# A change to a kernel

A Trainium2 kernel in raw Bass. Each change is traced through the code before it is run; then its result is given, and at the end why.

## The inputs

From the reference program:

~~~python
kernel_name = 'mk_cond_resid_d2_seqx_r4_aac9f7'
~~~

The reference program's inputs, by name, type and shape:

~~~text
x: float32 [8, 512, 256]
cond_256: float32 [8, 64]
L0_cond_Wqkv: float32 [768, 256]
L0_cond_bqkv: float32 [768]
L0_cond_Wout: float32 [256, 256]
L0_cond_bout: float32 [256]
L0_cond_Wc1: float32 [256, 320]
L0_cond_bc1: float32 [256]
L0_cond_Wc2: float32 [16, 256]
L0_cond_bc2: float32 [16]
L0_cond_We1: float32 [256, 64]
L0_cond_be1: float32 [256]
L0_cond_We2: float32 [256, 256]
L0_cond_be2: float32 [256]
L0_cond_ln_g: float32 [256]
L0_cond_ln_b: float32 [256]
L1_cond_rms_w: float32 [256]
L1_cond_wg_W: float32 [256, 8]
L1_cond_wg_b: float32 [8]
L1_cond_gg_W: float32 [64, 8]
L1_cond_gg_b: float32 [8]
L1_cond_W1: float32 [8, 256, 512]
L1_cond_b1: float32 [8, 512]
L1_cond_W2: float32 [8, 512, 512]
L1_cond_b2: float32 [8, 512]
L1_cond_W3: float32 [8, 512, 256]
L1_cond_b3: float32 [8, 256]
~~~

## The kernel

This version passes the check below. Parts that the changes do not touch are left out, as marked.

~~~python
import math
from contextlib import ExitStack
import numpy as np
import concourse.bass as bass
from concourse import mybir
P = 128
B, S, E = 8, 512, 256
H, HD = 16, 16
CD = 64
NX, M = 8, 512
T = B * S
ET = E // P
TT = S // P
G = 4
NG = H // G
HW = 32
SUM = HD
# ... lines 18 to 29 left out
TS = 256
TILES_MAX = 2 * T // TS + NX - 1
CAP = T + TS
ROW = E + 16
VW = E + HD
CW, DEST = E, E + NX
PADS = (S + TS) // P
WEIGHTS = (ET + M // P) * M + M // P * E
LAYERS = {"w1": (0, M), "w2": (ET * M, M), "w3": ((ET + M // P) * M, E)}
HALF = WEIGHTS // 2
QUARTER = WEIGHTS // 4
WSCALE = 16.0
MT = M // P
SUB = TS // P
# ... lines 44 to 50 left out
I32 = mybir.dt.int32
# ... lines 52 to 66 left out
PACKS = {
    "small": ("bq", "bk", "be1", "bc1", "rms_w", "boc", "wg", "gate_b", "bc2", "wc2", "ident", "count", "dest", "tri", "upto",
              "b1", "b2"),
    "cond": ("cT", "we1", "wc1c", "gg"),
    "norm": ("be2", "ln_g", "ln_b"),
    "coh": ("wc1x", "wv"),
    "field": ("woT", "we2"),
}
def packed():
    inside = {n for names in PACKS.values() for n in names}
    shapes = {n: s for n, s in SHAPES.items() if n not in inside}
    for name, names in PACKS.items():
        shapes[name] = [SHAPES[names[0]][0], sum(math.prod(SHAPES[n][1:]) for n in names)]
# ... lines 80 to 87 stand in the diff
        def sb(name, shape, dt=F32):
            return ctx.enter_context(nc.sbuf_tensor(name, shape, dt))
        banks = [ctx.enter_context(nc.psum_tensor(f"bank{i}", [P, 512], F32)) for i in range(8)]
        xs = nc.dram_tensor("xs", [NX * CAP + TS, ROW], F32).ap()
        parts_dram = nc.dram_tensor("parts_dram", [2, 2 * E, S], F16).ap()
        model(nc, ctx, dram, sb, banks, xs, parts_dram, out)
def shaped(flat, shape):
    names = "abcd"[:len(shape) - 1]
    sizes = dict(zip(names[1:], shape[2:]))
    return flat if len(names) == 1 else flat.rearrange(f"p ({' '.join(names)}) -> p {' '.join(names)}", **sizes)
def carve(flat, at, shape):
    size = int(np.prod(shape[1:]))
    return shaped(flat[0:shape[0], at:at + size], shape)
def after(engine, semaphore, count):
    if not (isinstance(count, int) and count == 0):
        engine.wait_ge(semaphore, count)
SHIFTS_AT = {14: (0, 1), 2: (1, 0), 6: (2, 0), 10: (3, 0)}
PLAN = {
# ... lines 106 to 116 left out
    11: [("at", 0, 0)],
    12: [("pj", 1, 2), ("count", 0, -1)],
    13: [("ot", 2, 0), ("pj", 3, 2)],
# ... lines 120 to 126 stand in the diff
LEAD = 6
FIRST, LAST = -28, B * SLOTS
FINAL = (B - 1) * SLOTS
# ... lines 130 to 134 left out
PROJECTIONS = (0, 2, 1, 3)
# ... lines 136 to 153 left out
    order = [t for s in range(FIRST, LAST) for t in shift_task(s) + tasks(s)]
# ... lines 155 to 163 left out
def model(nc, ctx, dram, sb, banks, xs, parts_dram, out):
    def sem(name):
        return ctx.enter_context(nc.semaphore(name))
    arena = sb("arena", [P, NX, 2, WEIGHTS], F16)
    def room(first, last):
        return arena[:, first:last, :, :].rearrange("p r c n -> p (r c n)")
    raw = sb("raw", [P, 2, HALF])
# ... lines 171 to 182 stand in the diff
    parts = carve(second, 0, [P, 2, 2 * ET, S])
    x_high, x_low = carve(second, 4 * ET * S, [P, 2, ET, S]), carve(second, 6 * ET * S, [P, 2, ET, S])
    q, k = (arena[:, 2:4, c, :].rearrange("p r (i n) -> p r i n", n=S) for c in range(2))
    pr = carve(room(4, 6).bitcast(F32), 0, [P, TT, G, S])
    sixth, seventh = room(6, 7).bitcast(F32), room(7, 8).bitcast(F32)
    v, att = carve(sixth, 0, [P, 2, TT, H + 1, SUM + 1]), carve(sixth, 2 * TT * (H + 1) * (SUM + 1), [P, TT, E])
    fv, attT = carve(seventh, 0, [P, TT, E]), carve(seventh, TT * E, [P, ET, S])
    xr = carve(seventh, TT * E + ET * S, [P, TT, E + NX])
    raw_words = raw[:, :, :].rearrange("p r n -> p (r n)")
    high, low, at = {}, {}, 0
# ... lines 193 to 196 left out
    lg = carve(raw_words, at // 2, [B, S])
    owned = [carve(raw_words, at // 2 + S, [P, EARLY, NX]), carve(raw_words, 0, [P, TILES_MAX + 2, 2 * NX])]
    product_of = [carve(raw_words, at // 2 + S + EARLY * NX, [P, EARLY, NX]),
                  carve(raw_words, 2 * NX * (TILES_MAX + 2), [P, TILES_MAX + 2, 2 * NX])]
    early = hh[0][:, :, :, :].rearrange("p r m n -> p (r m n)").bitcast(F32)
    crep = early[0:CD, :].rearrange("c (b p) -> c b p", p=P)
    vhalf = early[:, 0:2 * E].rearrange("p (t h d) -> p t h d", t=2, d=HD)
# ... lines 204 to 225 stand in the diff
            at += math.prod(SHAPES[n][1:])
    wgr = sb("wgr", [P, ET, NX])
    gbias = sb("gbias", [P, B, NX])
    cbias = sb("cbias", [P, ET, B])
    e1 = sb("e1", [P, ET, B])
    fpT = sb("fpT", [P, ET, B])
    st = sb("st", [B, 8])
    fa = sb("fa", [P, TT, B])
# ... lines 234 to 237 left out
    coh = sb("coh", [P, 2, TT, H])
# ... lines 239 to 247 left out
        sb(n, [P, TT]) for n in ("best_logit", "total", "inverse", "first_key", "second_key"))
# ... lines 249 to 253 left out
    NO = TILES_MAX + 2
    icount = sb("icount", [P, NX], I32)
# ... lines 256 to 258 left out
    order = sb("order", [P, NX], I32)
    used, number, wide = sb("used", [P, NO]), sb("number", [P, NO]), sb("wide", [P, NO])
    tables = [{n: sb(f"{n}{c}", [P, size], I32) for n in ("expert", "rank", "row")} for c, size in enumerate((EARLY, NO))]
    def entry(name, i):
# ... lines 263 to 269 stand in the diff
    fp_set = sem("fp_set")
    x_hi, x_lo = sem("x_hi"), sem("x_lo")
    parts_high, parts_done = sem("parts_high"), sem("parts_done")
    parts_out, stack_in = sem("parts_out"), sem("stack_in")
    lower_out, lower_in = sem("lower_out"), sem("lower_in")
    a_ready, a_read, b_ready, b_read = sem("a_ready"), sem("a_read"), sem("b_ready"), sem("b_read")
    mx_split, shift_in = sem("mx_split"), sem("shift_in")
    slots_free, out_copied = sem("slots_free"), sem("out_copied")
    misc_ready, misc_read = [sem("ready0"), sem("ready1")], [sem("read0"), sem("read1")]
    z_ready, ez_ready, coh_set = sem("z_ready"), sem("ez_ready"), sem("coh_set")
    fv_set, faded, xr_ready = sem("fv_set"), sem("faded"), sem("xr_ready")
    gates_kept = sem("gates_kept")
    squares, logit_link, logits_set, gate_exp = sem("squares"), sem("logit_link"), sem("logits_set"), sem("gate_exp")
    best_set, hot_set, row_link, picked_set = sem("best_set"), sem("hot_set"), sem("row_link"), sem("picked_set")
    v_set, vhalf_set, vpart_set = sem("v_set"), sem("vhalf_set"), sem("vpart_set")
    marked, placed, scattered = sem("marked"), sem("placed"), sem("scattered")
    slot_set = sem("slot_set")
    rows_kept, ends_set, filled = sem("rows_kept"), sem("ends_set"), sem("filled")
    link = sem("link")
    raw_in = [sem("raw_half0"), sem("raw_half1")]
    tile_in, tile_turned, tile_hi, tile_lo = sem("tile_in"), sem("tile_turned"), sem("tile_hi"), sem("tile_lo")
    made = [sem(f"layer{i}") for i in range(3)]
# ... lines 292 to 298 stand in the diff
    early_set, late_set = sem("early_set"), sem("late_set")
    a_bank, b_bank, pv_bank, misc = banks[0:3], banks[3:5], banks[5], banks[6:8]
    layer, t_bank, y_bank = [banks[1:3], banks[3:5]], banks[0], banks[5]
    bias = [w["b1"], w["b2"]]
    block = ctx.enter_context(nc.Block())
    def turns(engine, body):
# ... lines 305 to 307 left out
        with engine.Fori(0, (TILES_MAX - UNROLLED) // 2) as pair:
# ... lines 309 to 317 left out
        side, no = USES[t]
        engine.wait_ge(misc_read[side], no + 1)
    @block.sync
    def _(sp):
        def load(names, done):
            for n in names:
                sp.dma_start(w[n][tuple(slice(None) for _ in w[n].shape)], dram[n]).then_inc(done, 16)
        def load_x(b):
            sp.dma_start(xT[:, :, :], dram["xT"][:, :, b * S:(b + 1) * S]).then_inc(x_in, 16)
        def write_parts(n, b):
            i, done = PROJECTIONS[n], lower_out if b == 0 and n < 2 else parts_out
# ... lines 329 to 332 left out
            for c in range(2):
                sp.dma_start(parts_dram[c][i * P:(i + 1) * P, :], parts[:, c, i, :]).then_inc(done, 16)
# ... lines 335 to 345 left out
        def read_stack(b, j, pairs, done):
            for half in range(2):
                r = slice(half * ROW_HALF + j * HD, half * ROW_HALF + (j + 1) * HD)
                for stack, c, first in ((q, Q_PARTS[j], 0), (k, K_PARTS[j], E)):
                    here = parts_dram[c][first:first + E, :].rearrange("(i two d) n -> two d i n", two=2, d=HD)
                    sp.dma_start(stack[r, b % 2, pairs, :], here[half][:, pairs, :]).then_inc(done, 16)
# ... lines 352 to 451 left out
        for par in range(2):
# ... lines 453 to 457 left out
    def _(pool):
# ... lines 459 to 476 left out
        def field_values(b):
# ... lines 478 to 480 left out
            nc.gpsimd.tensor_tensor(fv[:, :, :], vsum[:, None, :].to_broadcast([P, TT, E]),
                                    fa[:, :, b:b + 1].to_broadcast([P, TT, E]), ALU.mult).then_inc(fv_set, 1)
        def bias_values(i, b):
            evicted(pool, ("v", i, b))
            pool.wait_ge(boc_set, 3)
            if i == 0 and b == 0:
                pool.wait_ge(third_in, 16 * len(THIRD_LOADS))
            here = v[:, b % 2, i, :, 0:HD]
            nc.gpsimd.tensor_tensor(here, here, bvx[:, :].rearrange("p (h d) -> p h d", d=HD), ALU.add).then_inc(v_set, 1)
        def sum_values(b):
# ... lines 491 to 495 left out
            nc.gpsimd.tensor_tensor(vpart[:, :].rearrange("p (h d) -> p h d", d=HD), vhalf[:, 0, :, :], vhalf[:, 1, :, :],
                                    ALU.add).then_inc(vpart_set, 1)
        def scale_logits(b):
            n = 3 * b
            pool.wait_ge(squares, TT * (b + 1))
            nc.gpsimd.tensor_scalar(ms[:, :], ssq[:, :], 1.0 / E, 1e-6, ALU.mult, ALU.add).then_inc(logit_link, 1)
# ... lines 502 to 508 left out
            nc.gpsimd.tensor_tensor(logit[:, :, :], logit[:, :, :], gbias[:, b:b + 1, :].to_broadcast([P, TT, NX]),
                                    ALU.add).then_inc(logits_set, 1)
        def lower_logits(b):
            pool.wait_ge(best_set, b + 1)
            nc.gpsimd.tensor_tensor(logit[:, :, :], logit[:, :, :], best_logit[:, :, None].to_broadcast([P, TT, NX]),
                                    ALU.subtract).then_inc(logits_set, 1)
        def mark(b):
            pool.wait_ge(hot_set, b + 1)
            nc.gpsimd.tensor_tensor(both[:, :, :], hot[:, 0, :, :], hot[:, 1, :, :], ALU.add).then_inc(marked, 1)
# ... lines 518 to 528 left out
        def keep_gate_inputs(b):
            pool.wait_ge(xr_in, 16 * (b + 1))
            pool.wait_ge(third_in, 16 * len(THIRD_LOADS))
            pool.wait_ge(v_set, TT * (b + 1))
            nc.gpsimd.tensor_copy(xr[:, :, E:E + NX], v[:, b % 2, :, H, 0:NX]).then_inc(gates_kept, 1)
        def add_out_bias(i):
            nc.gpsimd.tensor_tensor(xr[:, i, 0:E], xr[:, i, 0:E], w["bo"][:, :], ALU.add).then_inc(xr_ready, 1)
# ... lines 536 to 539 left out
            pool.wait_ge(row_link, 2 * b + 2)
        def scatter(first, last):
            for n in range(first, last):
                i, t = divmod(n, TT)
                pool.indirect_dma_start(out=xs, out_offset=bass.IndirectOffsetOnAxis(ap=slot[:, i, t:t + 1], axis=0),
                                        in_=rows[:, t, :], in_offset=None).then_inc(scattered, 16)
# ... lines 546 to 559 stand in the diff
        nc.gpsimd.memset(ssq[:, :], 0.0).then_inc(cleared, 1)
        nc.gpsimd.memset(ones16[:, :], 1.0).then_inc(cleared, 1)
        nc.gpsimd.memset(power[:, :], -0.5).then_inc(cleared, 1)
        nc.gpsimd.memset(bvx[:, E + NX:VW], 0.0).then_inc(cleared, 1)
        nc.gpsimd.memset(high["wv"][:, :, E + NX:VW], 0.0).then_inc(cleared, 1)
        nc.gpsimd.memset(low["wv"][:, :, E + NX:VW], 0.0).then_inc(cleared, 1)
        pool.wait_ge(second_in, 16 * len(SECOND_LOADS))
# ... lines 567 to 569 left out
        for s in range(FIRST, LAST):
            b, at = s // SLOTS, s % SLOTS
            if at == 1 and 0 <= b < B:
                evicted(pool, ("coh", 0, b))
                nc.gpsimd.tensor_scalar(z[:, :, :], z[:, :, :], -88.0, None, ALU.max).then_inc(z_ready, 1)
            if at == 2:
                if 0 <= b - 1 < B:
                    fade(1, b - 1)
                if 0 <= b < B:
                    pool.wait_ge(ez_ready, b + 1)
                    nc.gpsimd.tensor_scalar(coh[:, b % 2, :, :], ez[:, :, :], 1e-8 / KEEP, (1.0 + 1e-8) / KEEP,
                                            ALU.mult, ALU.add).then_inc(coh_set, 1)
# ... lines 582 to 588 stand in the diff
            if at == 8:
                if 0 <= b - 1 < B:
                    scale_logits(b - 1)
                if 0 <= b < B:
# ... lines 593 to 619 left out
        take_hidden(0, 0, 0)
        def body(i, par, nth):
            now = i if isinstance(i, int) else None
            take_hidden(0, i + 1, 1 - par)
            if now == 1:
                fade(1, B - 1)
            elif now == 5:
                lower_logits(B - 1)
            take_hidden(1, i, par)
            if now == 1:
                pool.wait_ge(rows_kept, 16 * (SNAPSHOT + 1))
# ... lines 631 to 637 stand in the diff
                mark(B - 1)
            elif now == 7:
                weigh_rows(B - 1)
# ... lines 641 to 646 left out
            elif now == 10:
                scatter(4, 6)
            elif now == 11:
# ... lines 650 to 657 stand in the diff
        def a_tile(s, n):
            h = s // TT % NG * G + head_of(n, True)
            at, par, no = s % TT, s // SLOTS % 2, s * G + n
# ... lines 661 to 666 left out
            r = slice(h % 2 * ROW_HALF, h % 2 * ROW_HALF + STACK)
            nc.tensor.matmul(a_bank[no % A_RING][:, :], q[r, par, h // 2, at * P:(at + 1) * P], k[r, par, h // 2, :],
                             start=True, stop=True).then_inc(a_ready, 1)
        def b_tile(s, n):
            h = s // TT % NG * G + n
            at, par, no = s % TT, s // SLOTS % 2, s * G + n
# ... lines 673 to 679 left out
        def pv(s):
            g, jt, par = s // TT % NG, s % TT, s // SLOTS % 2
# ... lines 682 to 684 left out
            if s % SLOTS == 0:
                pe.wait_ge(cleared, 11)
                pe.wait_ge(bank_cleared, 1)
                pe.wait_ge(v_set, TT * (s // SLOTS + 1))
            for h in range(G):
                last = nc.tensor.matmul(pv_bank[HW * h:HW * h + SUM + 1, :], v[:, par, jt, g * G + h, :], pr[:, jt, h, :],
                                        start=(jt == 0), stop=(jt == TT - 1), tile_position=(0, HW * h))
            last.then_inc(slots_free, 1)
        def inputs_ready(t):
            what, i, b = t
            if what in ("pj", "c1", "v"):
                pe.wait_ge(x_lo, b + 1)
# ... lines 697 to 699 left out
            if what in ("pj", "c1", "v"):
                pe.wait_ge(w_low, 1 + SPLIT.index("wc1x" if what == "c1" else "wv" if what == "v" else
                                                  "wq" if i < ET else "wk"))
# ... lines 703 to 711 stand in the diff
            elif what == "field":
                evicted(pe, ("fpT", 0, 0))
                pe.wait_ge(third_in, 16 * len(THIRD_LOADS))
            elif what == "fa":
                pe.wait_ge(field_set, 1)
            elif what == "coh":
                evicted(pe, ("c1", 0, b))
                evicted(pe, ("c1", 1, b))
                pe.wait_ge(third_in, 16 * len(THIRD_LOADS))
# ... lines 721 to 729 left out
            elif what == "op":
# ... lines 731 to 733 left out
                pe.wait_ge(third_in, 16 * len(THIRD_LOADS))
# ... lines 735 to 737 left out
        def thirds(out_ap, wh, wl, xh, xl, first, last, swap):
            for n, (wp, xp) in enumerate(((wh, xh), (wl, xh), (wh, xl))):
                a, c = (xp, wp) if swap else (wp, xp)
                done = nc.tensor.matmul(out_ap, a, c, start=(first and n == 0), stop=(last and n == 2),
                                        skip_group_check=True)
            return done
        def turned(m, src):
            for t in range(TT):
                last = nc.tensor.transpose(m[:, t * P:(t + 1) * P], src(t), w["ident"][:, :])
            return last
        def product(t):
# ... lines 749 to 753 left out
            if what in ("pj", "c1"):
                n = "wc1x" if what == "c1" else "wq" if i < ET else "wk"
                f = slice(i % ET * P, (i % ET + 1) * P)
                for e in range(ET):
                    last = thirds(m[:, :], high[n][:, e, f], low[n][:, e, f], x_high[:, b % 2, e, :], x_low[:, b % 2, e, :],
                                  e == 0, e == ET - 1, False)
            elif what == "v":
                r = slice(i * P, (i + 1) * P)
                for e in range(ET):
                    last = thirds(m[:, 0:VW], high["wv"][:, e, :], low["wv"][:, e, :], x_high[:, b % 2, e, r],
                                  x_low[:, b % 2, e, r], e == 0, e == ET - 1, True)
            elif what == "cond":
                for f in range(ET):
                    nc.tensor.matmul(m[:, f * B:(f + 1) * B], w["we1"][:, f * P:(f + 1) * P], w["cT"][:, :],
                                     start=(f == 0), stop=True, skip_group_check=True)
                    last = nc.tensor.matmul(m[:, (ET + f) * B:(ET + f + 1) * B], w["wc1c"][:, f * P:(f + 1) * P],
                                            w["cT"][:, :], start=False, stop=True, skip_group_check=True)
            elif what == "wog":
# ... lines 772 to 775 left out
                for e in range(ET):
                    last = nc.tensor.matmul(m[:, ET * NX:(ET + 1) * NX], bocr[:, e, :], wgr[:, e, :],
                                            start=False, stop=(e == ET - 1), skip_group_check=True)
            elif what == "gg":
                for c in range(B):
                    last = nc.tensor.matmul(m[:, c * NX:(c + 1) * NX], crep[:, c, :], w["gg"][:, :],
                                            start=(c == 0), stop=True, skip_group_check=True)
            elif what == "fp":
                for e in range(ET):
                    last = nc.tensor.matmul(m[0:B, 0:E], e1[:, e, :], w["we2"][:, e, :], start=(e == 0), stop=(e == ET - 1))
            elif what == "fpT":
                for e in range(ET):
                    last = nc.tensor.transpose(m[:, e * B:(e + 1) * B], fp[:, e * P:(e + 1) * P], w["ident"][0:B, 0:B])
            elif what == "field":
                for e in range(ET):
                    last = nc.tensor.matmul(m[0:B, :], fpT[:, e, :], w["pe"][:, e, :], start=(e == 0), stop=(e == ET - 1))
            elif what == "fa":
                for t2 in range(TT):
                    last = nc.tensor.transpose(m[:, t2 * B:(t2 + 1) * B], lg[:, t2 * P:(t2 + 1) * P], w["ident"][0:B, 0:B])
            elif what == "coh":
                for t2 in range(TT):
                    for e in range(ET):
                        last = nc.tensor.matmul(m[:, t2 * H:(t2 + 1) * H], hT[:, e, t2 * P:(t2 + 1) * P],
                                                w["wc2"][:, e, :], start=(t2 == 0 and e == 0), stop=(e == ET - 1),
                                                skip_group_check=True)
            elif what == "vs":
                last = nc.tensor.matmul(m[:, 0:E], ones[:, :], vpart[:, :], start=True, stop=True)
            elif what == "mt":
                turned_shift = m[0:G, 0:S // 2].bitcast(F16)
                for t2 in range(TT):
                    last = nc.tensor.transpose(turned_shift[:, t2 * P:(t2 + 1) * P], mxp[:, i % 2, t2, :], ident[:, :])
            elif what == "ot":
                last = turned(m, lambda t2: oT[:, t2 * P:(t2 + 1) * P])
            elif what == "at":
                last = turned(m, lambda t2: att[:, t2, i * P:(i + 1) * P])
            elif what == "op":
                for e in range(ET):
                    last = nc.tensor.matmul(m[:, 0:E + NX], attT[:, e, i * P:(i + 1) * P], wox[:, e, :],
                                            start=(e == 0), stop=(e == ET - 1))
            elif what == "count":
                marks = both[:, :, :].rearrange("p t e -> p (t e)")
                nc.tensor.matmul(m[:, 0:TT * NX], tri16[:, :], marks, start=True, stop=True, skip_group_check=True)
                for t2 in range(1, TT + 1):
                    last = nc.tensor.matmul(m[:, t2 * NX:(TT + 1) * NX], ones16[:, :], marks[:, 0:(TT + 1 - t2) * NX],
                                            start=False, stop=(t2 == TT), skip_group_check=True)
            last.then_inc(misc_ready[side], 1)
        def turn(i):
            pe.wait_ge(tile_in, (i + 1) * 16)
            after(pe, tile_lo, i)
            for e in range(ET):
                for s in range(SUB):
                    last = nc.tensor.transpose(t_bank[:, (e * SUB + s) * P:(e * SUB + s + 1) * P],
                                               x_tile[:, s, e * P:(e + 1) * P], w["ident"][:, :])
            last.then_inc(tile_turned, 1)
        def weights(name, part, e, k, cols):
            first, width = LAYERS[name]
            at = first + k * width + cols.start
            return arena[:, bass.ds(e, 1), part, at:at + cols.stop - cols.start].rearrange("p a n -> p (a n)")
        def hidden(which, i, par, e):
# ... lines 835 to 839 left out
            for m in range(MT):
                if m % 2 == 0 and not (isinstance(i, int) and i == 0):
                    pe.wait_ge(full_set[which], (i - 1) * MT + m + 2)
                out = layer[which][m // 2][:, m % 2 * TS:(m % 2 + 1) * TS]
                c = slice(m * P, (m + 1) * P)
                for k in range(K):
                    if which == 1 and m == 0:
                        pe.wait_ge(lo[0], i * MT + k + 1)
                    ah, al = (xh[:, k, :], xl[:, k, :]) if which == 0 else (hh[0][:, par, k, :], hl[0][:, par, k, :])
                    for n, (a, part) in enumerate(((ah, 0), (ah, 1), (al, 0))):
                        last = nc.tensor.matmul(out, weights(name, part, e, k, c), a,
                                                start=(k == 0 and n == 0),
                                                stop=(k == K - 1 and n == 2), skip_group_check=True)
                last.then_inc(made[which], 1)
        def final(i, par, e):
            after(pe, y_made, i)
            for s in range(SUB):
                r = slice(s * P, (s + 1) * P)
                for k in range(MT):
                    if s == 0:
                        pe.wait_ge(lo[1], i * MT + k + 1)
                    ah, al = hh[1][:, par, k, r], hl[1][:, par, k, r]
                    for n, (a, part) in enumerate(((ah, 0), (ah, 1), (al, 0))):
                        last = nc.tensor.matmul(y_bank[:, s * E:(s + 1) * E], a,
# ... lines 864 to 866 left out
            last.then_inc(made[2], 1)
# ... lines 868 to 892 left out
        def body(i, par, nth):
            now = i if isinstance(i, int) else None
            next_rank = rank_of(i + 1)
            if now is not None and i + 1 < NX:
# ... lines 897 to 903 stand in the diff
            if now == 1:
# ... lines 905 to 911 stand in the diff
        final(TILES_MAX - 1, (TILES_MAX - 1) % 2, rank_of(TILES_MAX - 1))
    @block.scalar
    def _(act):
# ... lines 915 to 918 left out
        def split_weights(n):
            act.wait_ge(*((first_in, 16 * len(FIRST_LOADS)) if n in FIRST_LOADS else (third_in, 16 * len(THIRD_LOADS))))
            nc.scalar.activation(high[n][:, :, 0:E], w[n][:, :, :], ACT.Copy, scale=PSCALE).then_inc(w_high, 1)
        def split_x(b):
# ... lines 923 to 926 left out
            nc.scalar.activation(x_high[:, b % 2, :, :], xT[:, :, :], ACT.Copy).then_inc(x_hi, 1)
        def take(t):
            what, i, b = t
            if what == "pj":
                m, done = ready(t)
                if b == 0:
                    act.wait_ge(second_in, 16 * len(SECOND_LOADS))
                after(act, parts_done, 4 * b)
                nc.scalar.activation(full[:, i, :], m[:, :], ACT.Identity, scale=1.0 / PSCALE,
                                     bias=w["bq" if i < ET else "bk"][:, i % ET:i % ET + 1]).then_inc(done, 1)
            elif what == "c1":
                m, done = ready(t)
                nc.scalar.activation(hT[:, i, :], m[:, :], ACT.Tanh, scale=1.0 / PSCALE,
                                     bias=cbias[:, i, b:b + 1]).then_inc(done, 1)
            elif what == "v":
                m, done = ready(t)
# ... lines 943 to 945 left out
                nc.scalar.activation(v[:, b % 2, i, :, 0:HD], m[:, 0:VW].rearrange("p (h d) -> p h d", d=HD), ACT.Copy,
                                     scale=1.0 / PSCALE).then_inc(done, 1)
            elif what == "at":
                m, done = ready(t)
                nc.scalar.activation(attT[:, i, :], m[:, :], ACT.Copy).then_inc(done, 1)
            elif what == "cond":
                m, done = ready(t)
                for f in range(ET):
                    nc.scalar.activation(e1[:, f, :], m[:, f * B:(f + 1) * B], ACT.Relu, bias=w["be1"][:, f:f + 1])
                for f in range(ET):
                    last = nc.scalar.activation(cbias[:, f, :], m[:, (ET + f) * B:(ET + f + 1) * B], ACT.Identity,
                                                bias=w["bc1"][:, f:f + 1])
                last.then_inc(done, 1)
            elif what == "field":
                m, done = ready(t)
                act.wait_ge(max_set, 1)
                nc.scalar.activation(lg[:, :], m[0:B, :], ACT.Exp, bias=st[:, 5:6], accum_out=st[:, 6:7]).then_inc(done, 1)
        def copy_out(s):
# ... lines 964 to 968 left out
            nc.scalar.activation(oT[:, :], pv_bank[:, :], ACT.Copy).then_inc(out_copied, 1)
# ... lines 970 to 979 left out
        def weigh(b):
            act.wait_ge(logits_set, 2 * b + 2)
            nc.scalar.activation(gate[:, :, :], logit[:, :, :], ACT.Exp).then_inc(gate_exp, 1)
        def split_quarter(rank, c):
            act.wait_ge(raw_in[c // 2], 16 * (rank + 1))
            if (rank, c) == (0, 0):
                act.wait_ge(parts_out, written_before(B))
                act.wait_ge(x_lo, B)
# ... lines 988 to 990 left out
            nc.scalar.activation(arena[:, rank, 0, c * QUARTER:(c + 1) * QUARTER], raw_quarter(c), ACT.Copy, scale=WSCALE)\
                .then_inc(split_hi, 1)
        def take_turned(i):
            act.wait_ge(tile_turned, i + 1)
            after(act, made[0], i * MT)
            nc.scalar.activation(xh[:, :, :].rearrange("p e n -> p (e n)"), t_bank[:, :], ACT.Copy).then_inc(tile_hi, 1)
        def take_hidden(which, i, par, splits=None):
# ... lines 998 to 1015 stand in the diff
                split_weights("wc1x")
                split_weights("wv")
            if scored(s):
# ... lines 1019 to 1023 left out
            if at == 10 and 0 <= b - 1 < B:
                weigh(b - 1)
# ... lines 1026 to 1037 left out
            elif s == FINAL + 15:
                take_hidden(0, 0, 0)
# ... lines 1040 to 1043 left out
        def body(i, par, nth):
            r, now = split_rank(i), i if isinstance(i, int) else None
            take_hidden(0, i + 1, 1 - par, r)
            take_turned(i + 2)
            if now == 2:
                take(("at", 1, B - 1))
# ... lines 1050 to 1058 stand in the diff
        V = nc.vector
        n_link = [0]
        def chain(ins):
# ... lines 1062 to 1079 left out
        def take(t):
            what, i, b = t
            side, no = USES[t]
            m, done = misc[side], misc_read[side]
# ... lines 1084 to 1086 left out
            if what == "wog":
                V.tensor_copy(wox[:, :, E:E + NX], m[:, 0:ET * NX].rearrange("p (f e) -> p f e", f=ET))
                V.tensor_copy(bvx[:, E:E + NX], m[:, ET * NX:(ET + 1) * NX]).then_inc(done, 1)
                dve.wait_ge(done, no + 1)
                V.memset(sq[:, 1:2], 0.0).then_inc(boc_set, 1)
            elif what == "gg":
# ... lines 1093 to 1095 left out
                V.tensor_tensor(gb, gb, w["gate_b"][:, 1:2, :].to_broadcast([P, B, NX]), ALU.add).then_inc(done, 1)
                dve.wait_ge(done, no + 1)
            elif what == "fp":
                chain(V.tensor_tensor(fp[:, :], m[0:B, 0:E], w["be2"][:, :], ALU.add))
                chain(V.reduce_sum(st[:, 0:1], fp[:, :], axis=X))
                V.tensor_scalar(st[:, 1:2], st[:, 0:1], 1.0 / E, None, ALU.mult).then_inc(done, 1)
                dve.wait_ge(done, no + 1)
# ... lines 1103 to 1110 left out
                V.tensor_tensor(fp[:, :], fp[:, :], w["ln_b"][:, :], ALU.add).then_inc(fp_set, 1)
            elif what == "fpT":
                V.tensor_copy(fpT[:, :, :], m[:, 0:ET * B].rearrange("p (k b) -> p k b", k=ET)).then_inc(done, 1)
            elif what == "field":
                V.tensor_reduce(st[:, 5:6], m[0:B, :], X, ALU.max, negate=True).then_inc(max_set, 1)
                dve.wait_ge(done, no + 1)
# ... lines 1117 to 1198 left out
        def early_table(step):
# ... lines 1200 to 1228 left out
            elif step == 6:
# ... lines 1230 to 1232 left out
                V.scalar_tensor_tensor(tables[0]["row"][:, :], w["count"][:, 0:n], float(TS), number[:, 0:n],
                                       ALU.mult, ALU.subtract).then_inc(early_set, 1)
        def late_table(step):
# ... lines 1236 to 1256 left out
            elif step == 4:
# ... lines 1258 to 1260 left out
                chain(V.scalar_tensor_tensor(number[:, :], number[:, :], float(-NX * CAP), used[:, :], ALU.add, ALU.mult))
                V.tensor_scalar(tables[1]["row"][:, :], number[:, :], float(NX * CAP), None, ALU.add).then_inc(late_set, 1)
        def split_weights(n):
            dve.wait_ge(w_high, SPLIT.index(n) + 1)
            V.scalar_tensor_tensor(low[n][:, :, 0:E], w[n][:, :, :], PSCALE, high[n][:, :, 0:E], ALU.mult, ALU.subtract)\
                .then_inc(w_low, 1)
        def take_turned(i):
            dve.wait_ge(tile_hi, i + 1)
            nc.vector.tensor_tensor(xl[:, :, :].rearrange("p e n -> p (e n)"), t_bank[:, :],
                                    xh[:, :, :].rearrange("p e n -> p (e n)"), ALU.subtract).then_inc(tile_lo, 1)
        def take_hidden(which, i, par, splits=None):
            for m in range(MT):
# ... lines 1273 to 1295 stand in the diff
            elif (rank, c) == (1, 0):
                side, no = USES["c1", 1, B - 1]
                dve.wait_ge(misc_ready[side], no + 1)
# ... lines 1299 to 1304 left out
            elif (rank, c) == (6, 0):
                evicted_at = USES["at", 1, B - 1]
                dve.wait_ge(misc_ready[evicted_at[0]], evicted_at[1] + 1)
# ... lines 1308 to 1318 stand in the diff
        for f in range(ET):
            chain(V.tensor_scalar(wgr[:, f, :], w["wg"][:, f, :], w["rms_w"][:, f:f + 1], None, ALU.mult))
        V.memset(sq[:, 0:1], 0.0).then_inc(wgr_set, 1)
        V.tensor_scalar(high["wv"][:, :, E:E + NX], wgr[:, :, :], PSCALE, None, ALU.mult).then_inc(wg_set, 1)
# ... lines 1323 to 1329 stand in the diff
            b, at = s // SLOTS, s % SLOTS
            if s == -18:
                split_weights("wc1x")
                split_weights("wv")
# ... lines 1334 to 1400 left out
def kernel(**inputs):
# ... lines 1402 to 1405 left out
    dram = {}
    for n, shape in INPUTS.items():
        assert list(arrays[n].shape) == shape, n
        dram[n] = nc.dram_tensor("in_" + n, shape, F32, kind="ExternalInput").ap()
# ... lines 1410 to 1463 left out
~~~

## The check

Each version is built for the chip and then run in the instruction-level simulator with its race detector on. The run must end, and the outputs must be finite and agree with the reference within bounds. A version can fail by a data race, a semaphore race, a deadlock, NaN or inf, wrong values, a read of memory that it has not written, or a refusal by the build. The simulator fills memory that was never written with NaN and refuses most reads of bytes that still belong to an earlier tile.

## Change 1, to the kernel above

~~~diff
--- before.py
+++ after.py
@@ -80,8 +80,9 @@
     return shapes
 INPUTS = packed()
 FIRST_LOADS = ("wq", "wk")
-SECOND_LOADS = ("small", "cond", "field", "norm")
+SECOND_LOADS = ("small", "cond")
 THIRD_LOADS = ("coh", "pe", "wo", "bv", "bo")
+FOURTH_LOADS = ("field", "norm")
 SPLIT = ("wq", "wk", "wc1x", "wv")
 def program(nc, dram, out):
     with ExitStack() as ctx:
@@ -120,7 +121,7 @@
     14: [],
     15: [("c1", 1, 1)],
 }
-SETUP_PLAN = {-27: ["cond"], -18: ["wog"], -17: ["fp"], -12: ["fpT", "gg"], -11: ["field"], -9: ["fa"]}
+SETUP_PLAN = {-27: ["cond"], -18: ["wog"], -17: ["fp"], 1: ["fpT"], 2: ["gg"], 3: ["field"], 5: ["fa"]}
 ROUTE_AT = {(9, 0): 0, (10, 1): 1, (11, 0): 2, (11, 1): 3, (12, 0): 4, (13, 1): 5}
 SLOTS = NG * TT
 BIAS_AT = {14: 14, 15: 15, 0: 16, 1: 17}
@@ -171,12 +172,12 @@
     x_tile = sb("x_tile", [P, SUB, E])
     x_parts = sb("x_parts", [P, 2, ET, TS], F16)
     xh, xl = x_parts[:, 0, :, :], x_parts[:, 1, :, :]
-    hf = [sb(f"hf{i}", [P, 2, MT, TS]) for i in range(2)]
+    hf = [sb(f"hf{i}", [P, MT, TS]) for i in range(2)]
     hh = [sb(f"hh{i}", [P, 2, MT, TS], F16) for i in range(2)]
     hl = [sb(f"hl{i}", [P, 2, MT, TS], F16) for i in range(2)]
-    y = sb("y", [P, SUB, E])
+    y = sb("y", [P, 2, SUB, E])
     tag = sb("tile_tag", [P, 2, SUB, ROW - E])
-    y_dest = sb("y_dest", [P, SUB], I32)
+    y_dest = sb("y_dest", [P, 2, SUB], I32)
     b3 = sb("w_b3", INPUTS["b3"])
     first, second = room(0, 1).bitcast(F32), room(1, 2)
     xT, full, hT = carve(first, 0, [P, ET, S]), carve(first, ET * S, [P, 2 * ET, S]), carve(first, 3 * ET * S, [P, ET, S])
@@ -204,22 +205,22 @@
     vpart = early[:, 2 * E:3 * E]
     x_words = x_parts[:, :, :, :].rearrange("p c e n -> p (c e n)").bitcast(F32)
     ones, z, ez = carve(x_words, E, [P, P]), carve(x_words, E + P, [P, TT, H]), carve(x_words, E + P + TT * H, [P, TT, H])
-    y_words = y[:, :, :].rearrange("p s e -> p (s e)")
+    y_words = y[:, :, :, :].rearrange("p r s e -> p (r s e)")
     fp, sq = carve(y_words, 0, [B, E]), carve(y_words, E, [B, E])
     b3_words = b3[:, :, :].rearrange("p x e -> p (x e)")
     oT, vsum, bvx = carve(b3_words, 0, [P, S]), carve(b3_words, S, [P, E]), carve(b3_words, S + E, [P, VW])
     shift = carve(b3_words[:, S + E + VW:S + E + VW + S].bitcast(F16), 0, [G, 2, S])
-    hf_words = [a[:, :, :, :].rearrange("p r m n -> p (r m n)") for a in hf]
+    pr_words = room(4, 6).bitcast(F32)
     hh_words = hh[1][:, :, :, :].rearrange("p r m n -> p (r m n)").bitcast(F32)
     bocr = carve(hh_words, 3 * E, [P, ET, P])
     wox = sb("wox", [P, ET, E + NX])
-    hl_words = hl[0][:, :, :, :].rearrange("p r m n -> p (r m n)").bitcast(F32)
+    hl_words = [a[:, :, :, :].rearrange("p r m n -> p (r m n)").bitcast(F32) for a in hl]
     small = sb("small", INPUTS["small"])
     w = {n: carve(region_, at, SHAPES[n]) for region_, at, n in (
-        (hf_words[0], 0, "wq"), (hf_words[0], ET * E, "wk"), (hf_words[1], 0, "pe"), (x_words, 0, "bo"))}
+        (pr_words, 0, "wq"), (pr_words, ET * E, "wk"), (hl_words[1], 0, "pe"), (x_words, 0, "bo"))}
     w.update(wo=wox[:, :, 0:E], bv=bvx[:, 0:E], b3=b3)
-    for name, words, at in (("small", small, 0), ("cond", hl_words, 0), ("norm", hh_words, 0),
-                            ("coh", hf_words[0], 2 * ET * E), ("field", hf_words[1], ET * S)):
+    for name, words, at in (("small", small, 0), ("cond", hl_words[0], 0), ("norm", hh_words, 0),
+                            ("coh", pr_words, 2 * ET * E), ("field", pr_words, 4 * ET * E)):
         w[name] = carve(words, at, INPUTS[name])
         for n in PACKS[name]:
             w[n] = carve(words, at, SHAPES[n])
@@ -263,7 +264,7 @@
         late = not isinstance(i, int) or i >= EARLY
         return tables[late][name][0:1, bass.ds(i, 1)]
     x_in, xr_in = sem("x_in"), sem("xr_in")
-    first_in, second_in, third_in = sem("first_in"), sem("second_in"), sem("third_in")
+    first_in, second_in, third_in, fourth_in = (sem(n + "_in") for n in ("first", "second", "third", "fourth"))
     w_high, w_low, wg_set, wgr_set, boc_set = sem("w_high"), sem("w_low"), sem("wg_set"), sem("wgr_set"), sem("boc_set")
     cleared, ones_set, bank_cleared = sem("cleared"), sem("ones_set"), sem("bank_cleared")
     max_set, field_exp, field_set = sem("max_set"), sem("field_exp"), sem("field_set")
@@ -292,7 +293,7 @@
     full_set = [sem(f"full{i}") for i in range(2)]
     hi = [sem(f"hi{i}") for i in range(2)]
     lo = [sem(f"lo{i}") for i in range(2)]
-    y_made, y_done, y_out = sem("y_made"), sem("y_done"), sem("y_out")
+    y_made, y_done, y_out = sem("y_made"), sem("y_done"), [sem("y_out0"), sem("y_out1")]
     tag_in = [sem(f"tag_in{i}") for i in range(2)]
     b3_in = sem("b3_in")
     split_hi, split_lo = sem("split_hi"), sem("split_lo")
@@ -546,14 +547,14 @@
         def take_hidden(which, i, par):
             for m in range(MT):
                 pool.wait_ge(hi[which], i * MT + m + 1)
-                nc.gpsimd.tensor_tensor(hl[which][:, par, m, :], hf[which][:, par, m, :], hh[which][:, par, m, :],
+                nc.gpsimd.tensor_tensor(hl[which][:, par, m, :], hf[which][:, m, :], hh[which][:, par, m, :],
                                         ALU.subtract).then_inc(lo[which], 1)
                 if which == 1 and m == MT - 2 and not (isinstance(i, int) and i == 0):
                     pool.wait_ge(y_done, i)
-        def scatter_result():
+        def scatter_result(par):
             for s in range(SUB):
-                pool.indirect_dma_start(out=out, out_offset=bass.IndirectOffsetOnAxis(ap=y_dest[:, s:s + 1], axis=0),
-                                        in_=y[:, s, :], in_offset=None, compute_op=ALU.add).then_inc(y_out, 16)
+                pool.indirect_dma_start(out=out, out_offset=bass.IndirectOffsetOnAxis(ap=y_dest[:, par, s:s + 1], axis=0),
+                                        in_=y[:, par, s, :], in_offset=None, compute_op=ALU.add).then_inc(y_out[par], 16)
         nc.gpsimd.memset(ones[:, :], 1.0).then_inc(cleared, 1)
         nc.gpsimd.memset(v[:, :, :, 0:H, SUM:SUM + 1], 1.0).then_inc(cleared, 1)
         nc.gpsimd.memset(rows[:, :, :], 0.0).then_inc(cleared, 1)
@@ -582,7 +583,7 @@
             for t in tasks(s - 1):
                 if t[0] == "v":
                     bias_values(t[1], t[2])
-            if at == 5 and 0 <= b + 2 < B:
+            if at == 5 and 0 < b + 2 < B:
                 split_x(b + 2)
             if at == 6 and 0 <= b < B:
                 sum_values(b)
@@ -631,7 +632,7 @@
             elif now == UNROLLED - 1:
                 pool.wait_ge(rows_kept, 16 * B)
             if now != 0:
-                scatter_result()
+                scatter_result(1 - par)
             if now == 4:
                 scale_logits(B - 1)
             elif now == 6:
@@ -650,8 +651,9 @@
                 scatter(6, 8)
         turns(pool, body)
         pool.wait_ge(y_done, TILES_MAX)
-        scatter_result()
-        pool.wait_ge(y_out, 16 * SUB * TILES_MAX)
+        scatter_result((TILES_MAX - 1) % 2)
+        for par in range(2):
+            pool.wait_ge(y_out[par], 16 * SUB * ((TILES_MAX + 1 - par) // 2))
         pool.wait_ge(scattered, 16 * 2 * TT * B)
     @block.tensor
     def _(pe):
@@ -703,9 +705,11 @@
             elif what == "cond":
                 pe.wait_ge(second_in, 16 * len(SECOND_LOADS))
             elif what in ("wog", "gg"):
+                pe.wait_ge(fourth_in, 16 * len(FOURTH_LOADS))
                 pe.wait_ge(boc_set, 2)
                 pe.wait_ge(wgr_set, 1)
             elif what == "fp":
+                pe.wait_ge(fourth_in, 16 * len(FOURTH_LOADS))
                 evicted(pe, ("cond", 0, 0))
             elif what == "fpT":
                 pe.wait_ge(fp_set, 1)
@@ -897,7 +901,7 @@
                 pe.wait_ge(split_lo, 4 * (i + 2))
             hidden(0, i + 1, 1 - par, next_rank)
             turn(i + 2)
-            if now in (0, 3, 7):
+            if now in (0, 3):
                 for t in tail_tasks(now):
                     product(t)
             hidden(1, i, par, rank_of(i))
@@ -905,7 +909,7 @@
                 pe.wait_ge(out_copied, B * NG)
             if now != 0:
                 final(i - 1, 1 - par, rank_of(i - 1))
-            if now in (1, 2):
+            if now in (1, 2, 7):
                 for t in tail_tasks(now):
                     product(t)
         turns(pe, body)
@@ -998,18 +1002,21 @@
             e = act.value_load(entry("expert", i), min_val=0, max_val=NX - 1)
             for m in range(MT):
                 act.wait_ge(made[which], i * MT + m // 2 * 2 + 2)
-                if not (isinstance(i, int) and i < 2):
-                    act.wait_ge(lo[which], (i - 1) * MT)
-                nc.scalar.activation(hf[which][:, par, m, :], layer[which][m // 2][:, m % 2 * TS:(m % 2 + 1) * TS],
+                if not (isinstance(i, int) and i < 1):
+                    act.wait_ge(lo[which], (i - 1) * MT + m + 1)
+                nc.scalar.activation(hf[which][:, m, :], layer[which][m // 2][:, m % 2 * TS:(m % 2 + 1) * TS],
                                      ACT.Relu, bias=bias[which][:, bass.ds(e, 1), m], scale=1.0 / WSCALE)\
                     .then_inc(full_set[which], 1)
                 if splits is not None and m % 2 == 1:
                     split_quarter(splits, m // 2 + 2 * which)
-        for n in SECOND_LOADS:
-            act.dma_start(w[n][tuple(slice(None) for _ in w[n].shape)], dram[n]).then_inc(second_in, 16)
+        def load(names, done):
+            for n in names:
+                act.dma_start(w[n][tuple(slice(None) for _ in w[n].shape)], dram[n]).then_inc(done, 16)
+        load(SECOND_LOADS, second_in)
         split_x(0)
         split_weights("wq")
         split_weights("wk")
+        load(FOURTH_LOADS, fourth_in)
         for s in range(FIRST, LAST):
             b, at = s // SLOTS, s % SLOTS
             if s == -18:
@@ -1050,9 +1057,9 @@
             if now == 4:
                 for t in range(TT):
                     square_rows(t, B - 1)
+            elif now == 6:
+                weigh(B - 1)
             take_hidden(1, i, par, r)
-            if now == 5:
-                weigh(B - 1)
         turns(act, body)
     @block.vector
     def _(dve):
@@ -1273,23 +1280,23 @@
                 dve.wait_ge(full_set[which], i * MT + m + 1)
                 if m == 0 and not (isinstance(i, int) and i < 2):
                     dve.wait_ge(made[which + 1], (i - 1) * (MT if which == 0 else 1))
-                nc.vector.tensor_copy(hh[which][:, par, m, :], hf[which][:, par, m, :]).then_inc(hi[which], 1)
+                nc.vector.tensor_copy(hh[which][:, par, m, :], hf[which][:, m, :]).then_inc(hi[which], 1)
                 if splits is not None and m % 2 == 1:
                     split_quarter(splits, m // 2 + 2 * which)
         def take_final(i, par, nth):
             e = dve.value_load(entry("expert", i), min_val=0, max_val=NX - 1)
             dve.wait_ge(made[2], i + 1)
-            after(dve, y_out, i * 16 * SUB)
+            after(dve, y_out[par], (nth - 1) * 16 * SUB)
             for s in range(SUB):
-                last = nc.vector.scalar_tensor_tensor(y[:, s, :], y_bank[:, s * E:(s + 1) * E], 1.0 / WSCALE,
+                last = nc.vector.scalar_tensor_tensor(y[:, par, s, :], y_bank[:, s * E:(s + 1) * E], 1.0 / WSCALE,
                                                       w["b3"][:, bass.ds(e, 1), :].rearrange("p a n -> p (a n)"),
                                                       ALU.mult, ALU.add)
             last.then_inc(y_made, 1)
             dve.wait_ge(tag_in[par], 16 * nth)
             dve.wait_ge(y_made, i + 1)
             for s in range(SUB):
-                nc.vector.tensor_scalar(y[:, s, :], y[:, s, :], tag[:, par, s, bass.ds(e, 1)], None, ALU.mult)
-            nc.vector.tensor_copy(y_dest[:, :], tag[:, par, :, DEST - E]).then_inc(y_done, 1)
+                nc.vector.tensor_scalar(y[:, par, s, :], y[:, par, s, :], tag[:, par, s, bass.ds(e, 1)], None, ALU.mult)
+            nc.vector.tensor_copy(y_dest[:, par, :], tag[:, par, :, DEST - E]).then_inc(y_done, 1)
         def split_quarter(rank, c):
             if (rank, c) == (0, 0):
                 dve.wait_ge(parts_done, 4 * B)
@@ -1308,11 +1315,15 @@
             dve.wait_ge(split_hi, 4 * rank + c + 1)
             hi_part, lo_part = (arena[:, rank, n, c * QUARTER:(c + 1) * QUARTER] for n in range(2))
             V.scalar_tensor_tensor(lo_part, raw_quarter(c), WSCALE, hi_part, ALU.mult, ALU.subtract).then_inc(split_lo, 1)
-        V.memset(pv_bank[:, :], 0.0).then_inc(bank_cleared, 1)
-        for half in range(2):
+        def set_units(half):
             r = slice(half * ROW_HALF + HW, (half + 1) * ROW_HALF)
             V.memset(k[r, :, :, :].bitcast(F32), UNIT_PAIR).then_inc(ones_set, 1)
+        V.memset(pv_bank[:, :], 0.0).then_inc(bank_cleared, 1)
+        set_units(0)
+        dve.wait_ge(x_hi, 1)
+        V.tensor_tensor(x_low[:, 0, :, :], xT[:, :, :], x_high[:, 0, :, :], ALU.subtract).then_inc(x_lo, 1)
         split_weights("wq")
+        split_weights("wk")
         dve.wait_ge(second_in, 16 * len(SECOND_LOADS))
         V.tensor_copy(crep[:, :, :], w["cT"][:, :, None].to_broadcast([CD, B, P])).then_inc(boc_set, 1)
         V.tensor_copy(bocr[:, :, :], w["boc"][:, :, None].to_broadcast([P, ET, P])).then_inc(boc_set, 1)
@@ -1323,7 +1334,7 @@
         dve.wait_ge(wg_set, 1)
         V.scalar_tensor_tensor(low["wv"][:, :, E:E + NX], wgr[:, :, :], PSCALE, high["wv"][:, :, E:E + NX],
                                ALU.mult, ALU.subtract).then_inc(wg_set, 1)
-        split_weights("wk")
+        set_units(1)
         dve.wait_ge(cleared, 11)
         chain(V.tensor_copy(start[:, :], region[:, :]))
         for s in range(FIRST, LAST):
~~~

### Trace

1. The hunks in order.
- Loads: `SECOND_LOADS` keeps `small` and `cond`; `field` and `norm` become `FOURTH_LOADS` on `fourth_in`.
- `SETUP_PLAN`: `fpT`, `gg`, `field`, `fa` move from slots -12, -11, -9 to 1, 2, 3, 5.
- Buffers: `hf` loses its parity dimension; `y` and `y_dest` gain one.
- Placement: `wq`, `wk`, `coh` and `field` move to `pr_words`; `pe` moves to `hl_words[1]`.
- Semaphores: `fourth_in` is new and `y_out` becomes a pair.
- Pool: `take_hidden` reads the single `hf`; `scatter_result(par)`; `split_x(0)` is dropped; the final waits are per parity.
- PE: `fourth_in` waits; tail tasks of turn 7 follow `final`.
- ACT: a new `lo` wait before `hf`; loads split in two; `weigh(B - 1)` moves to turn 6.
- DVE: `hf` and `y` indices, the `y_out[par]` wait, its own batch 0 `x_low`, `split_weights("wk")` earlier, the second `set_units` later.

2. Space. `hf` falls from 2·4·256·4 = 8192 to 4096 bytes for each of two tensors. `y` grows by 2·256·4 = 2048 bytes and `y_dest` by 8. The total shrinks. `pe` needs ET·S = 1024 words, assuming [P, 2, 512]; `hl[1]` holds 2·4·256 fp16 = 1024 words, so it fits exactly.

3. Placement in `pr`. It has 4·4·512 = 8192 words. `wq` takes 0-511, `wk` 512-1023, `coh` begins at 1024, and `field` at 2048. With two 512-word members `coh` ends at 2048. Could the first attention write to `pr` overtake a reader? The PE readers of `field`, `wog` at -18 and `fp` at -17, precede the score matmuls that feed `pr`. The Trainium skill says matmuls complete in program order, so a later `b_ready` covers them. The DVE splits of `wc1x` and `wv` stand at slot -18, ahead of the maxima whose shifts those scores use. No early overwrite shows in the printed lines.

4. Load counts. `cond` waits 32 on `second_in`, and two loads give 32. `wog` and `fp` wait 32 on `fourth_in`, given by `load(FOURTH_LOADS, fourth_in)`. DVE reads `be2` only after the `fp` product, which followed that wait. ACT issues these loads after the `wk` split, which needs only `first_in`. Closed.

5. Batch 0 split. Pool's old `split_x(0)` ran at s = -27 (b = -2, at = 5); `0 < b + 2` removes it. DVE now does `dve.wait_ge(x_hi, 1)` and one subtraction with `.then_inc(x_lo, 1)`. Could Pool's batch 1 increment meet the wait for 1? It comes at s = -11 and follows the next use of the single `xT`; reloading that buffer must follow batch 0's split, but the SP wait is left out. `w_low` still counts `wq`, `wk`, `wc1x`, `wv` in `SPLIT` order.

6. Moved setup tasks. `crep` occupies words 0-1023 of `early` on 64 partitions, and `vhalf` with `vpart` use words 0-767. `gg` now reads `crep` at slot 2, and `sum_values(0)` writes at slot 6. Is that ordered? Pool's `split_x(2)` at slot 5 needs ACT's third `x_hi`, and ACT by then follows score work from PE; the exact ACT lines are left out. Program positions agree, but the edge cannot be closed from the printed text. `fp` lies in `y`, unused until the experts, so it survives to slot 1. `gbias` is first read for batch 0 at slot 24. `pe` and `cond` stay until the expert phase reuses `hl`.

7. `field` at slot 3. DVE increments `max_set`, then waits on ACT's `done`; ACT waits `max_set`. The pair alone makes progress. Whether a wait on score tiles sits between them is in the left out slot order. The `misc` counts come from `USES`, so turns on each bank remain consistent.

8. Single `hf`. For tile 1, m = 0, ACT waits `lo` ≥ 1; for m = 3, ≥ 4; for tile 20, m = 2, ≥ 79. Each is Pool's subtraction of the same m in the previous tile, and Pool itself waited for DVE's `hi`. Both old readers are therefore finished. Is there a cycle? Pool's m = 3 of tile j in layer 1 waits `y_done` j, hence DVE's final j-1 and PE's `final(j - 1)` in body j. PE there needs `lo[1]` of j-1 and `y_made` j-1, both older. ACT's layer 1 work on tile j+1 is not needed, so no cycle forms.

9. The tail moves. `lower_logits(B - 1)` is in Pool body 5 before its layer 1 work; ACT's `weigh` in body 6 waits for it. ACT's layer 0 tile 7 before that needs Pool's tile 6 from body 5. PE's turn 7 task now follows `final(6)`, which needs `y_made` 6 from DVE's final 5. Neither asks for the task it precedes.

10. Result buffers. TILES_MAX = 2·4096/256 + 7 = 39. Even tiles number 20, odd 19; `(39 + 1 - par) // 2` gives 20 and 19. DVE reuses y half `par` after `(nth - 1) * 32`: tile 2 (nth 2) waits 32 on `y_out[0]`, tile 38 (nth 20) waits 608. Pool's `scatter_result(1 - par)` in body i sends tile i-1 after `y_done` ≥ i. SBUF is safe.

11. Is the DRAM side also safe? Before, tile i's `y` was written only after all i·32 counts, so the accumulating scatters of successive tiles were serial. Now tile i waits only through tile i-2, so scatters i-1 and i have no completion wait between them. Different experts can hold the same token, so they can add to the same `out` row. The Trainium skill warns that an accumulating DMA must wait for an earlier one on the same bytes, and that one queue does not order them. On the chip this is a real exposure.

12. How that would show in the check. The scatters' destinations come from `y_dest` at run time, over the whole `out`. The two `s` scatters of one tile already fly together without a wait and name the whole `out`; the `xs` scatters do the same on one queue. A detector working on the whole tensor would object to those too. One working on exact rows would object only to the new pair. Values are little threatened: a tile's matmuls separate the scatters, at least 3·(2·4 + 4·4)·256 + 3·2·4·256 = 24576 streamed columns, about 10 µs at 2.4 GHz, against about 2 µs fixed cost per DMA.

13. Weighing. The buffer reuse, counts and initial loads close. The riskiest access is the accumulating scatter of tile i beside tile i-1, with only the tile spacing between them and no semaphore; a data race is the leading failure, followed by the unseen edge for `crep`. The SBUF side closes with `after(dve, y_out[par], (nth - 1) * 16 * SUB)`. Since dynamic scatters to one tensor are already in flight together, the forecast leans to a pass, with real doubt.

Verdict before the run: it passes the check (chance of passing: 60 in 100).

### Result

The version failed with a data race.

~~~text
RaceCondition: Single-core race (core 0)
READ(out) without proper synchronization with prior op WRITE(out) that updates y_out0 to 16, but this READ only waited on y_out0 >= 0. Both are SDMA packets (numbered per (queue, engine) ring, over the whole run, in the order their producers registered them): prior is packet #56 on SWDGE queue 0 (qPoolDynamic) engine 0; current is packet #58 on SWDGE queue 0 (qPoolDynamic) engine 0: same ring (engine 0), but no packet from #56 up to (not including) #58 carries DMB, and a bit on the later packet itself orders nothing before it. Remedy: DMB on the earlier packet (or one between them) if the prod [cut]
Prior Instruction I-2347 :  PL DMACopy out=[dt.float32@out_set:[[256, 4352], [1, 256]]] in=[dt.float32@y_set:[[1024, 128], [1, 256]], dt.int32@y_dest_set:[[4, 128], [1, 1]], R[Pool_last_index_2345]] queue=qPoolDynamic mode=Copy oob_is_err=True cce_op=AluOpType.add single_packet=False ant_dge_precooked=False  update:S[y_out0]+=16
Current Instruction I-2370 :  PL DMACopy out=[dt.float32@out_set:[[256, 4352], [1, 256]]] in=[dt.float32@y_set+512:[[1024, 128], [1, 256]], dt.int32@y_dest_set+2:[[4, 128], [1, 1]], R[Pool_last_index_2368]] queue=qPoolDynamic mode=Copy oob_is_err=True cce_op=AluOpType.add single_packet=False ant_dge_precooked=False  update:S[y_out1]+=16
~~~

## Trying a fix

Step 11 found this. I-2347 sends `y_set` on `y_out0`; I-2370, from `y_set+512` (`par` 1, `s` 0) on `y_out1`, reads `out` having waited only for `y_out0 >= 0`. Pool must wait for the other parity's full count before each tile's scatters, the last included.

~~~diff
--- before.py
+++ after.py
@@ -633,4 +633,5 @@
                 pool.wait_ge(rows_kept, 16 * B)
             if now != 0:
+                after(pool, y_out[par], (nth - 1) * 16 * SUB)
                 scatter_result(1 - par)
             if now == 4:
@@ -652,4 +653,5 @@
         turns(pool, body)
         pool.wait_ge(y_done, TILES_MAX)
+        pool.wait_ge(y_out[1], 16 * SUB * (TILES_MAX // 2))
         scatter_result((TILES_MAX - 1) % 2)
         for par in range(2):
~~~

In body i Pool sends tile i-1, and tile i-2 has parity `par`: i = 2 waits for 32 on `y_out[0]`, i = 38 for 608, and the last scatter for 608 on `y_out[1]`. Each count was issued a turn earlier, so no cycle forms, and the next increment of that semaphore follows the wait. The two halves of `y` stay. The open risk is a second fault hidden behind this one, such as `crep`, though those accesses come before the reported one. Chance of passing: 85 in 100.

The patched version passed the check.

The run confirms that making Pool wait for tile i-2 before it scatters tile i-1 ends the reported race and brings no deadlock; it was not run on a chip, and neither wait was tested alone. The counts take `nth` as i // 2 + 1 in Pool's `body`; the lines of `turns` that set it are left out. The patch cures the fault. It gives up overlap between successive tiles' scatters, while both halves of `y` stay. DVE could instead wait on the other parity before the `tensor_copy` that increments `y_done`; that was not run.

## Why change 1 failed

The deciding rule is the Trainium skill's: an accumulate must wait for an earlier one on the same bytes, or an addition can be lost. Before change 1, DVE's `after(dve, y_out, i * 16 * SUB)` ahead of tile i's `y`, with Pool's scatter following `y_done`, kept successive tiles apart. A token routed to two experts likely supplies the shared row. A chip is exposed to lost additions; not run.

The trace in hindsight. Step 11 found the fault exactly, and step 12 argued it away. It said "Values are little threatened" from about 10 µs of matmuls. That count, 24576 columns, is right, and the run, which ended at the race, does not judge the values. But elapsed time is not a semaphore, and the skill page cited in step 11 accepts only the completion semaphore.

Step 12 also treated the two `s` scatters of one tile as precedent. They likely concern different rows of a single tile, whereas successive tiles can belong to different experts and repeat a token. Since those two name the whole `out` and the earlier version passed, a detector working on the whole tensor was already unlikely; that left the row case, which step 12 itself said would object to the new pair. `after(dve, y_out[par], (nth - 1) * 16 * SUB)` is zero for tile 1, which showed this before the run.

Step 13 named a data race as the leading failure, yet leaned to a pass on the same false precedent of scatters already in flight together. Step 10's SBUF finding stands. The code behind the `crep` doubt of step 6 is unchanged in the patched version, and the check raised nothing there.

To carry over. When a result buffer is doubled and its completion semaphore split by parity, check whether the old single wait also kept successive accumulating DMAs to the same DRAM rows apart. Compute time between them replaces no semaphore wait.
